# A change to a kernel

A Trainium2 kernel in raw Bass. Each change is traced through the code before it is run; then its result is given, and at the end why.

## The inputs

From the reference program:

~~~python
kernel_name = 'mk_adaln_d1_jaxref_r4_8d4f0b'
~~~

The reference program's inputs, by name, type and shape:

~~~text
L0_attn_x: float32 [8, 512, 256]
L0_attn_Wq: float32 [256, 256]
L0_attn_bq: float32 [256]
L0_attn_Wk: float32 [256, 256]
L0_attn_bk: float32 [256]
L0_attn_Wv: float32 [256, 256]
L0_attn_bv: float32 [256]
L0_attn_Wo: float32 [256, 256]
L0_attn_bo: float32 [256]
L0_ffn_weight: float32 [256, 256]
L0_ffn_bias: float32 [256]
L0_c: float32 [8, 256]
L0_wmod: float32 [256, 1536]
~~~

## The kernel

This version passes the check below. Parts that the changes do not touch are left out, as marked.

~~~python
from contextlib import ExitStack
import concourse.bass as bass
from concourse import mybir
ALU = mybir.AluOpType
ACT = mybir.ActivationFunctionType
F32 = mybir.dt.float32
F32R = mybir.dt.float32r
BF16 = mybir.dt.bfloat16
F8 = mybir.dt.float8e4
AX_X = mybir.AxisListType.X
P = 128
HEADS = 16
# ... lines 13 to 18 left out
def adaln_block(nc, x, wq, bq, wk, bk, wv, bv, wo, bo, wf, bf, cond, wmod, out):
    B, L, D = x.shape
    NT = L // P
    NC = D // P
# ... lines 23 to 26 left out
    MODS = wmod.shape[1] // D
    assert P % DH == 0 and L == 512 and D == 256
    OFFS = [0]
    while 2 * max(OFFS[-1], 1) < L or OFFS[-1] == 0:
        OFFS.append(max(1, 2 * OFFS[-1]))
    NO = len(OFFS)
# ... lines 33 to 37 left out
    SHIFTED = [n for n in range(NO) if 0 < OFFS[n] < P]
# ... lines 39 to 42 left out
    GA, GB, CB, SB = range(4)
    NROWS = 4
    NSPLIT = 3
    NX1 = 3
    rows_dram = nc.dram_tensor("mod_rows", [B, NROWS, D], F32, kind="Internal")
    cols_dram = nc.dram_tensor("mod_cols", [B, P, 2 * NC], F32, kind="Internal")
    bias_dram = nc.dram_tensor("gated_biases", [B, NSPLIT, 2, D], BF16, kind="Internal")
    v_dram = nc.dram_tensor("v_rows", [2, P + L, D], F32, kind="Internal")
    bq_dram = nc.dram_tensor("q_bias_rows", [1, NSPLIT, D], BF16, kind="Internal")
    with ExitStack() as ctx:
        def sb(name, shape, dt=F32):
            return ctx.enter_context(nc.sbuf_tensor(name, shape, dt))
        def sem(name):
            return ctx.enter_context(nc.semaphore(name))
        ps01, ps23, ps45, ps67 = (ctx.enter_context(nc.psum_tensor(f"ps{i}", [P, 2, 512], F32)) for i in range(4))
        ident = sb("ident", [P, P])
# ... lines 59 to 62 left out
        ones3 = sb("ones3", [NSPLIT, L], BF16)
        w_raw = sb("w_raw", [P, 5, NC, D])
        wT = sb("wT", [P, 5, NC, D])
# ... lines 66 to 68 left out
        bias_q = sb("bias_q", [NSPLIT, D], BF16)
        wf_amax = sb("wf_amax", [P, NC * NB])
        wf_scale = sb("wf_scale", [P, NC * NB])
        wf_inv = sb("wf_inv", [P, NC * NB])
# ... lines 73 to 80 stand in the diff
        cols8 = sb("cols8", [P, B, 2 * NC])
        row_ga = sb("row_ga", [P, 1, D])
# ... lines 83 to 85 left out
        x_in = sb("x_in", [P, NT, D])
        x_norm = sb("x_norm", [P, NT, D])
        dump = sb("dump", [P, NT, D])
        hT = sb("hT", [P, NC, L])
        kT = sb("kT", [P, 2, NC, L])
# ... lines 91 to 94 left out
        v_shift = sb("v_shift", [P, len(SHIFTED), NT, D])
        v_mean = sb("v_mean", [P, NC])
        attnT = w_raw[:, 0:2, :, :].rearrange("p a c k -> p (a c k)").rearrange("p (c l) -> p c l", l=L)
        sum1, negmean1, sq1, var1, rstd1, shift1 = (sb(nm, [P, NT]) for nm in
                                                    ("sum1", "negmean1", "sq1", "var1", "rstd1", "shift1"))
        sum2, negmean2, sq2, var2, rstd2, shift2 = (sb(nm, [P, NT]) for nm in
# ... lines 101 to 103 left out
        prod = sb("prod", [P, NO, NC, L])
# ... lines 105 to 114 left out
        scores = ps67[:, :, :].rearrange("p k (t c) -> p (k t) c", c=TCOL)[:, :, 0:NS * HEADS].rearrange(
            "p t (s h) -> p t s h", h=HEADS)
        wo_g = sb("wo_g", [P, NC, D])
        wf_g = sb("wf_g", [P, NC, D])
# ... lines 119 to 125 stand in the diff
        q8 = sb("q8", [P, NT * D], F8)
        xd = zq[:, :].rearrange("p (t c) -> p t c", c=D)
        xdT = w_raw[:, 2:4, :, :].rearrange("p a c k -> p (a c k)").rearrange("p (c l) -> p c l", l=L)
        outb = sb("outb", [P, NT, D])
        cond_sb, cond_e, cond_r, silu = (h2[0:B, i, :] for i in range(NT))
        brow = zq[0:B, 0:2 * D].rearrange("b (i c) -> b i c", c=D)
        bq_row, bq_rest = (zq[0:1, i * D:i * D + D] for i in (2, 3))
        sgn, mag = outb[0:B, 0:2, :], outb[0:B, 2:4, :]
# ... lines 134 to 140 left out
        s_brow = sem("bias_rows_loaded")
        s_w_in = [sem(f"{nm}_loaded") for nm in ("wq", "wk", "wv", "wo", "wf")]
        s_wmod = [sem(f"wmod_{nm}_loaded") for nm in ("columns", "rows")]
        s_spill = sem("modulation_spilled")
        s_const = sem("constants_made")
        s_cset = sem("setup_dve_step")
        s_aset = sem("setup_act_step")
        s_pset = sem("setup_pe_step")
        s_wTe = sem("weights_transposed")
        s_split = sem("gated_biases_split")
        s_xin = sem("x_in_loaded")
# ... lines 152 to 157 left out
        s_xres = sem("x_res_loaded")
        s_out = sem("out_stored")
        s_ln1 = sem("layer_norm1_act_step")
        s_ln1d = sem("layer_norm1_dve_step")
        s_var1 = sem("layer_norm1_variance_ready")
        s_rs1 = sem("layer_norm1_pool_step")
        s_ln2 = sem("layer_norm2_act_step")
        s_ln2d = sem("layer_norm2_dve_step")
        s_var2 = sem("layer_norm2_variance_ready")
# ... lines 167 to 169 left out
        s_hT = sem("hT_ready")
        s_q = sem("q_in_psum")
        s_kp = sem("k_in_psum")
        s_k = sem("k_ready")
# ... lines 174 to 176 left out
        s_v = sem("v_ready")
        s_vpad = sem("v_rows_padded")
        s_vout = sem("v_rows_spilled")
        s_shift = [sem(f"v_shifted_by_{OFFS[n]}") for n in SHIFTED]
        s_prod = sem("qk_products_ready")
# ... lines 182 to 187 left out
        s_d = sem("scores_less_max")
# ... lines 189 to 212 left out
        CONST_SUM = 6 + 4 * NC
        CONST_ALL = CONST_SUM + NO + 1
        SETUP_COLS, SETUP_MOD, SETUP_ROWS, SETUP_WF = 6, 7, 14, 20
        NBQ, NGATED = 5, 5
        NLN1, NRS1, NLN2, NLN2D, NRS2 = 3, 2, 3, 3, 2
        NPOST = 3
        NSM = 5
        TILE = [(t // 2, (t % 2) * D) for t in range(NT)]
        LAST = B - 1
        STEPS = range(-3, LAST)
        TAIL = LAST - 3
# ... lines 224 to 236 left out
        def modulate(engine, ops, b):
            engine.wait_ge(s_rowm, 16 * b + 16)
            engine.wait_ge(s_x1n, b + 1)
            ops.tensor_tensor(x1_norm[:, :, :], x1_norm[:, :, :], rows_mod[:, 0:1, :].broadcast_to([P, NT, D]),
                              ALU.mult).then_inc(s_mod, 1)
# ... lines 242 to 244 left out
            ops.tensor_tensor(h2[:, :, :], x1_norm[:, :, :], rows_mod[:, 1:2, :].broadcast_to([P, NT, D]),
                              ALU.add).then_inc(s_h2, 1)
        block = ctx.enter_context(nc.Block())
        @block.sync
# ... lines 249 to 275 stand in the diff
                sp.wait_ge(s_xnorm, b)
                sp.dma_start(x_in[:, :, :], tokens(x[b])).then_inc(s_xin, 16)
            def load_cols(b):
                sp.wait_ge(s_hT, NC * b)
                sp.dma_start(cols[:, :], cols_dram.ap()[b]).then_inc(s_cols, 16)
            def load_rows_mod(b):
                if b > 0:
                    sp.wait_ge(s_h2, b)
                sp.dma_start(rows_mod[:, :, :], rows_dram.ap()[b, CB:SB + 1].partition_broadcast(P)).then_inc(s_rowm, 16)
            def load_row_gb(b):
                if b > 0:
                    sp.wait_ge(s_wfg, b)
                sp.dma_start(row_gb[:, :, :], rows_dram.ap()[b, GB:GB + 1].partition_broadcast(P)).then_inc(s_rowgb, 16)
            def load_row_ga(b):
                if b > 0:
                    sp.wait_ge(s_wog, b)
                sp.dma_start(row_ga[:, :, :], rows_dram.ap()[b, GA:GA + 1].partition_broadcast(P)).then_inc(s_rowga, 16)
            def load_bias_att(b):
                if b > 0:
                    sp.wait_ge(s_yp, b)
                sp.dma_start(bias_att[:, :], bias_dram.ap()[b, :, 0]).then_inc(s_batt, 16)
            def load_bias_ffn(b):
                if b > 0:
                    sp.wait_ge(s_ffp, 2 * b)
                sp.dma_start(bias_ffn[:, :], bias_dram.ap()[b, :, 1]).then_inc(s_bffn, 16)
            def load_x_res(b):
                sp.wait_ge(s_x1, b)
                sp.dma_start(x_res[:, :, :], tokens(x[b])).then_inc(s_xres, 16)
            def spill_v(b):
                sp.wait_ge(s_v, NC * (b + 1))
                sp.dma_start(tokens(v_dram.ap()[b % 2, P:]), v_base[:, b % 2, :, :]).then_inc(s_vout, 16)
                sp.wait_ge(s_vout, 16 * b + 16)
            def shift_v(b, n):
                i = SHIFTED.index(n)
                if b > 0:
                    sp.wait_ge(s_pv, NO * (b - 1) + n + 1)
                first = P - OFFS[n]
                sp.dma_start(v_shift[:, i, :, :],
                             tokens(v_dram.ap()[b % 2, first:first + L])).then_inc(s_shift[i], 16)
            def store(b):
                sp.wait_ge(s_outb, 2 * b + 2)
                sp.dma_start(tokens(out[b]), outb[:, :, :]).then_inc(s_out, 16)
            def store_last(half_):
                sp.wait_ge(s_outb, 2 * LAST + half_ + 1)
                t = slice(2 * half_, 2 * half_ + 2)
                sp.dma_start(tokens(out[LAST])[:, t, :], outb[:, t, :]).then_inc(s_out, 16)
            sp.wait_ge(s_cset, SETUP_COLS)
            sp.dma_start(cols_dram.ap().rearrange("b p k -> p b k"), cols8[:, :, :]).then_inc(s_spill, 16)
# ... lines 324 to 349 stand in the diff
                if has(b - 2):
                    load_rows_mod(b - 1)
                if has(b - 3):
                    load_row_gb(b - 2)
                spill_v(b + 1)
                shift_v(b + 1, 1)
                shift_v(b + 1, 2)
                if has(b + 3):
                    load_cols(b + 3)
                shift_v(b + 1, 3)
                if has(b - 1):
# ... lines 361 to 372 stand in the diff
            load_row_gb(LAST - 2)
            load_bias_att(LAST)
            load_x_res(LAST)
            load_bias_ffn(LAST - 2)
            store(LAST - 3)
            load_row_gb(LAST - 1)
# ... lines 379 to 386 left out
            sp.wait_ge(s_out, 16 * (B + 1))
        @block.gpsimd
        def _(pool):
            nc.gpsimd.memset(ident[:, :], 0.0).then_inc(s_const, 1)
            pool.wait_ge(s_const, 1)
# ... lines 392 to 426 left out
            def gate_projection(b):
                pool.wait_ge(s_rowga, 16 * b + 16)
                if b == 0:
                    pool.wait_ge(s_wTe, 4)
                else:
                    pool.wait_ge(s_yp, b)
                nc.gpsimd.tensor_tensor(wo_g[:, :, :], wT[:, 3, :, :],
                                        row_ga[:, :, :].broadcast_to([P, NC, D]), ALU.mult).then_inc(s_wog, 1)
# ... lines 435 to 442 left out
            def rstd_before(b):
# ... lines 444 to 446 left out
                nc.gpsimd.tensor_tensor(rstd1[:, :], var1[:, :], minus_half[:, :], ALU.pow).then_inc(s_rs1, 1)
                pool.wait_ge(s_rs1, NRS1 * b + 1)
                nc.gpsimd.tensor_tensor(shift1[:, :], negmean1[:, :], rstd1[:, :], ALU.mult).then_inc(s_rs1, 1)
            def rstd_after(b):
                pool.wait_ge(s_var2, b + 1)
                nc.gpsimd.tensor_tensor(rstd2[:, :], var2[:, :], minus_half[:, :], ALU.pow).then_inc(s_rs2, 1)
                pool.wait_ge(s_rs2, NRS2 * b + 1)
                nc.gpsimd.tensor_tensor(shift2[:, :], negmean2[:, :], rstd2[:, :], ALU.mult).then_inc(s_rs2, 1)
            def add(b, n):
# ... lines 456 to 459 left out
                dst = pv_buf[:, b % 2, t:NT, :]
                nc.gpsimd.tensor_tensor(dst, dst, ring(b, n)[:, t:NT, :], ALU.add).then_inc(s_add, 1)
            def add_last(n):
                pool.wait_ge(s_pv, NO * LAST + n + 1)
                if n > LAST_POOL[0]:
                    pool.wait_ge(s_add, NADD * LAST + LAST_POOL.index(n))
# ... lines 466 to 473 stand in the diff
                    gate_ffn(b - 3)
                if has(b):
                    add(b, 1)
                    add(b, 2)
                    add(b, 3)
                    add(b, 4)
# ... lines 480 to 486 stand in the diff
                    rstd_after(b - 1)
                if has(b):
                    add(b, 7)
                    add(b, 8)
                    add(b, 9)
# ... lines 492 to 504 left out
        def _(pe):
            pe.wait_ge(s_const, 3)
            pe.wait_ge(s_cset, 3)
# ... lines 508 to 521 stand in the diff
                if i == 3:
                    pe.wait_ge(s_wTe, 3)
                if i == 4:
                    pe.wait_ge(s_cset, SETUP_WF)
                    pe.wait_ge(s_x1, 1)
                ps = (ps01, ps67, ps45, ps45, ps67)[i]
                for k in range(NC):
                    for c in range(NC):
                        mm = nc.tensor.transpose(ps[:, k, P * c:P * c + P], w_raw[:, i, c, P * k:P * k + P],
                                                 ident[:, :])
                mm.then_inc(s_pset, 1)
            weight_transposes(1)
# ... lines 534 to 572 stand in the diff
                    pe.wait_ge(s_const, 6)
# ... lines 574 to 584 stand in the diff
                if b == 0:
                    pe.wait_ge(s_wTe, 3)
                    pe.wait_ge(s_k, NC)
                else:
                    pe.wait_ge(s_s, 2 * b)
                    pe.wait_ge(s_k, NC * (b + 1))
                for k2 in (1, 0):
                    for t in (2 * k2, 2 * k2 + 1):
                        col = TILE[t][1]
                        for k in range(NC):
                            mm = nc.tensor.matmul(ps23[:, k2, col:col + D], h_cen[:, k, P * t:P * t + P],
                                                  wT[:, 2, k, :], start=(t % 2 == 0 and k == 0),
                                                  stop=(t % 2 == 1 and k == NC - 1), skip_group_check=True)
                    mm.then_inc(s_vp, 1)
            def v_means(b):
                pe.wait_ge(s_hT, NC * (b + 1))
                if b == LAST:
                    pe.wait_ge(s_x1, LAST)
                else:
                    pe.wait_ge(s_d, b + 2)
                if has(b - 2) and b + 1 < LAST:
                    pe.wait_ge(s_xdT, b - 1)
                for c in range(NC):
                    for k in range(NC):
                        mm = nc.tensor.matmul(ps67[:, 0, c:c + 1], wT[:, 2, k, P * c:P * c + P],
                                              h_sum[:, b % 4, k:k + 1], start=(k == 0), stop=(k == NC - 1))
                mm.then_inc(s_vmp, 1)
            def attention_transposes(b):
# ... lines 613 to 617 left out
                for t in range(NT):
                    for c in range(NC):
                        mm = nc.tensor.transpose(ps67[:, c, P * t:P * t + P], pv_buf[:, b % 2, t, P * c:P * c + P],
                                                 ident[:, :])
                mm.then_inc(s_attp, 1)
            def head_sums(b, which):
                pe.wait_ge(s_prod, NO * b + max(SETS[which]) + 1)
# ... lines 625 to 631 stand in the diff
                if which < 2:
                    for c in range(NC):
                        for g, n in enumerate(SETS[which]):
                            mm = nc.tensor.matmul(ps23[32 * g:32 * g + 32, 1, :], sel_sum[:, which, c, :],
                                                  prod[:, n, c, :], start=(c == 0 and which == 0),
# ... lines 637 to 643 stand in the diff
                    for c in range(NC):
                        for i, n in enumerate(SETS[which]):
                            g = 2 * c + i
                            mm = nc.tensor.matmul(ps23[32 * g:32 * g + 32, 0, :], sel_sum[:, 0, c, :],
                                                  prod[:, n, c, :], start=True, stop=True, skip_group_check=True)
                if which:
# ... lines 650 to 659 stand in the diff
                    pe.wait_ge(s_x1, b - 1)
                if has(b - 4):
                    pe.wait_ge(s_outb, 2 * (b - 3))
                for t in range(NT):
                    col = TCOL * (t % 2)
                    nc.tensor.transpose(ps67[:, t // 2, col:col + P], s_sb[:, P * t:P * t + P], ident[:, :])
                for t in range(NT):
                    col = TCOL * (t % 2) + P
                    mm = nc.tensor.matmul(ps67[:, t // 2, col:col + P // 2], s2_sb[:, P * t:P * t + P], fold[:, :],
                                          start=True, stop=True, skip_group_check=True)
                mm.then_inc(s_T, 1)
            def project(b):
# ... lines 672 to 677 left out
                for t in range(NT):
                    k2, col = TILE[t]
                    for k in range(NC):
                        mm = nc.tensor.matmul(ps67[:, k2, col:col + D], attnT[:, k, P * t:P * t + P],
                                              wo_g[:, k, :], start=False, stop=(t % 2 == 1 and k == NC - 1))
                mm.then_inc(s_yp, 1)
            def xd_transposes(b):
# ... lines 685 to 692 left out
                for t in range(NT):
                    for c in range(NC):
                        mm = nc.tensor.transpose(ps[:, c, P * t:P * t + P], xd[:, t, P * c:P * c + P], ident[:, :])
                mm.then_inc(s_xdTp, 1)
            def ffn(b, half_):
                ps = ps67 if b < TAIL else ps23
                if half_ == 0:
# ... lines 700 to 703 left out
                    else:
                        pe.wait_ge(s_s, 2 * B)
# ... lines 706 to 709 left out
                for t in (2 * half_, 2 * half_ + 1):
                    col = TILE[t][1]
                    for k in range(NC):
                        mm = nc.tensor.matmul(ps[:, half_, col:col + D], xdT[:, k, P * t:P * t + P], wf_g[:, k, :],
                                              start=False, stop=(t % 2 == 1 and k == NC - 1))
# ... lines 715 to 723 stand in the diff
                if pre:
                    v_rows(b + 1)
# ... lines 726 to 728 left out
                if ahead:
                    h_transposes(b + 2, 1)
# ... lines 731 to 740 stand in the diff
                if pre:
                    head_sums(b + 1, 0)
# ... lines 743 to 745 left out
                if pre:
# ... lines 747 to 771 left out
        def _(act):
            act.wait_ge(s_cond, 16)
            nc.scalar.activation(cond_e[:, :], cond_sb[:, :], ACT.Exp, scale=-1.0).then_inc(s_aset, 1)
            act.wait_ge(s_pset, 1)
            nc.scalar.activation(siluT[:, :, :], ps23[:, 0, 0:NC * B].rearrange("p (k b) -> p k b", b=B),
                                 ACT.Copy).then_inc(s_aset, 1)
            def evacuate_weight(i):
                act.wait_ge(s_pset, (4, 3, 6, 8, 9)[i])
                ps = (ps01, ps67, ps45, ps45, ps67)[i]
                nc.scalar.activation(wT[:, i, :, :], ps[:, :, 0:D], ACT.Copy).then_inc(s_wTe, 1)
            def norm(src, dst, rstd, shift, done):
                for t in range(NT):
                    ins = nc.scalar.activation(dst[:, t, :], src[:, t, :], ACT.Identity,
                                               scale=rstd[:, t:t + 1], bias=shift[:, t:t + 1])
                ins.then_inc(done, 1)
            def sums_before(b):
                act.wait_ge(s_xin, 16 * b + 16)
                for t in range(NT):
# ... lines 790 to 804 stand in the diff
                if b > 0:
                    act.wait_ge(s_hTp, b)
                norm(x_in, x_norm, rstd1, shift1, s_xnorm)
            def sums_after(b):
                act.wait_ge(s_x1, b + 1)
                for t in range(NT):
                    ins = nc.scalar.activation(dump[:, t, :], x1[:, b % NX1, t, :], ACT.Identity,
                                               accum_out=sum2[:, t:t + 1])
                ins.then_inc(s_ln2, 1)
            def squares_after(b):
# ... lines 815 to 817 left out
                nc.scalar.activation(negmean2[:, :], sum2[:, :], ACT.Copy, scale=-1.0 / D).then_inc(s_ln2, 1)
                act.wait_ge(s_ln2, NLN2 * b + 2)
                for t in range(NT):
                    ins = nc.scalar.activation(dump[:, t, :], x1[:, b % NX1, t, :], ACT.Square,
                                               bias=negmean2[:, t:t + 1], accum_out=sq2[:, t:t + 1])
                ins.then_inc(s_ln2, 1)
                act.wait_ge(s_ln2, NLN2 * b + 3)
                nc.scalar.activation(var2[:, :], sq2[:, :], ACT.Copy, scale=1.0 / D, bias=LN_EPS).then_inc(s_var2, 1)
# ... lines 826 to 830 left out
            def h_modulated(b, c):
                act.wait_ge(s_hTp, NC * (b + 1) - c)
                if b == 0:
                    act.wait_ge(s_cset, SETUP_COLS)
                    mod_cols = cols8[:, 0, :]
                else:
                    act.wait_ge(s_cols, 16 * b)
# ... lines 838 to 844 stand in the diff
                act.wait_ge(s_hT, NC * (b + 1))
                if b > 0:
                    act.wait_ge(s_vp, NC * b)
                    act.wait_ge(s_hcen, b)
                nc.scalar.activation(h_off[:, :], h_sum[:, b % 4, :], ACT.Copy, scale=-1.0 / L).then_inc(s_hoff, 1)
                act.wait_ge(s_hoff, b + 1)
                for c in range(NC):
                    ins = nc.scalar.activation(h_cen[:, c, :], hT[:, c, :], ACT.Identity, bias=h_off[:, c:c + 1])
                ins.then_inc(s_hcen, 1)
            def evacuate_k(b, j):
                act.wait_ge(s_kp, NC * (b + 1) - j)
                if b > 1:
                    act.wait_ge(s_prod, NO * (b - 1))
                nc.scalar.activation(kT[:, b % 2, j, :], ps23[:, j, :], ACT.Identity,
                                     bias=bias_cols[:, j:j + 1]).then_inc(s_k, 1)
# ... lines 860 to 866 left out
            def evacuate_attention(b):
# ... lines 868 to 878 left out
                for c in range(NC):
                    ins = nc.scalar.activation(attnT[:, c, :], ps67[:, c, :], ACT.Identity, bias=v_mean[:, c:c + 1])
                ins.then_inc(s_att, 1)
            def evacuate_xd(b):
# ... lines 883 to 885 left out
                ps = ps67 if b < TAIL else ps01
                for c in range(NC):
                    ins = nc.scalar.activation(xdT[:, c, :], ps[:, c, :], ACT.Copy)
                ins.then_inc(s_xdT, 1)
            def quantised(b):
                act.wait_ge(s_const, 3)
# ... lines 892 to 894 left out
                nc.scalar.activation(q8[:, :], zq[:, :], ACT.Identity, bias=tie[:, 0:1],
                                     saturate=False).then_inc(s_q8, 1)
            def exps(b):
                act.wait_ge(s_max, b + 1)
                nc.scalar.activation(em[:, :, :], mx0[:, :, :], ACT.Exp, scale=-INV_SCALE).then_inc(s_em, 1)
                act.wait_ge(s_d, b + 1)
# ... lines 901 to 922 stand in the diff
                if has(b - 3):
                    quantised(b - 3)
                if main:
                    exps(b)
                if b == 0:
                    evacuate_k(1, 1)
# ... lines 929 to 949 left out
                if b == 1:
                    evacuate_weight(4)
# ... lines 952 to 954 left out
                if b >= 0:
                    act.wait_ge(s_T, b + 1)
# ... lines 957 to 962 stand in the diff
            exps(LAST)
            evacuate_xd(LAST - 3)
# ... lines 965 to 977 left out
        def _(dve):
            def chain(s, per, b):
                k = [0]
                def link(ins):
                    k[0] += 1
# ... lines 983 to 990 stand in the diff
                nc.vector.tensor_tensor(mean2[:, :], stats2[:, :, 1], stats2[:, :, 4], ALU.add)
                nc.vector.tensor_tensor(diff2[:, :], stats2[:, :, 1], stats2[:, :, 4], ALU.subtract)
                link(nc.vector.tensor_tensor(var[:, :], stats2[:, :, 2], stats2[:, :, 5], ALU.add))
                nc.vector.tensor_scalar(negmean[:, :], mean2[:, :], -0.5, None, ALU.mult)
                nc.vector.tensor_scalar(var[:, :], var[:, :], 1.0 / D, LN_EPS, ALU.mult, ALU.add)
                link(nc.vector.scalar_tensor_tensor(out=diff2[:, :], in0=diff2[:, :], scalar=0.25, in1=diff2[:, :],
                                                    op0=ALU.mult, op1=ALU.mult))
                nc.vector.tensor_tensor(var[:, :], var[:, :], diff2[:, :], ALU.add).then_inc(done, 1)
                assert k[0] == NLN2D
            link, k = chain(s_cset, 0, 0)
            dve.wait_ge(s_aset, 1)
# ... lines 1002 to 1007 stand in the diff
            linkq(nc.vector.tensor_tensor(bq_rest[:, :], bq_row[:, :], bq_split[:, 0, :], ALU.subtract))
            linkq(nc.vector.tensor_copy(bq_split[:, 1, :], bq_rest[:, :]))
# ... lines 1010 to 1021 stand in the diff
            assert k[0] == SETUP_COLS
            def setup_rows():
# ... lines 1024 to 1038 stand in the diff
                link(nc.vector.tensor_tensor(gated8[:, :, :], rows8[:, GA:GB + 1, :], brow[:, :, :], ALU.mult))
                assert k[0] == SETUP_ROWS
            def setup_ffn_weight():
                link, k = chain(s_cset, 0, 0)
                k[0] = SETUP_ROWS
                dve.wait_ge(s_w_in[4], 16)
                dve.wait_ge(s_const, 3)
                wf_b = w_raw[:, 4, :, :].rearrange("p c (g k) -> p (c g) k", k=BLOCK)
                wf_qb = wf_q[:, :].rearrange("p (g k) -> p g k", k=BLOCK)
                link(nc.vector.tensor_reduce(wf_amax[:, :], wf_b, AX_X, ALU.max, apply_absolute_value=True))
                link(nc.vector.tensor_scalar(wf_scale[:, :], wf_amax[:, :], TO_E4M3 / FP6_MAX, TO_E4M3 * MX_EPS,
                                             ALU.mult, ALU.max))
                link(nc.vector.reciprocal(wf_inv[:, :], wf_scale[:, :]))
                link(nc.vector.tensor_tensor(wf_b, wf_b, over(wf_inv[:, :], BLOCK), ALU.mult))
                link(nc.vector.tensor_scalar(wf_q[:, :], w_raw[:, 4, :, :].rearrange("p c k -> p (c k)"), TIE_DOWN,
# ... lines 1054 to 1062 stand in the diff
                o = OFFS[n]
                nc.vector.tensor_tensor(prod[:, n, :, o:L], ps01[:, :, o:L], kT[:, b % 2, :, 0:L - o],
                                        ALU.mult).then_inc(s_prod, 1)
            def residual(b):
                dve.wait_ge(s_yp, b + 1)
                dve.wait_ge(s_xres, 16 * b + 16)
                nc.vector.tensor_tensor(x1[:, b % NX1], by_token(ps67), x_res[:, :, :], ALU.add).then_inc(s_x1, 1)
            def block_maxima(b):
                link, k = chain(s_post, NPOST, b)
# ... lines 1072 to 1123 left out
            def pv_product(b, n):
# ... lines 1125 to 1141 left out
                else:
                    if NADD * b + n > NRING:
                        dve.wait_ge(s_add, NADD * b + n - NRING)
                    dst = ring(b, n)
# ... lines 1146 to 1152 left out
                nc.vector.tensor_tensor(dst[:, t:NT, :].rearrange("p t (h e) -> p t h e", e=DH),
                                        v_n.rearrange("p t (h e) -> p t h e", e=DH), weights,
                                        ALU.mult).then_inc(s_pv, 1)
            def add_last(n):
# ... lines 1157 to 1161 left out
                dst = pv_buf[:, LAST % 2, t:NT, :]
                nc.vector.tensor_tensor(dst, dst, ring(LAST, n)[:, t:NT, :], ALU.add).then_inc(s_addl, 1)
            def merge_last():
                dve.wait_ge(s_addl, len(LAST_DVE))
# ... lines 1166 to 1172 stand in the diff
                        for n in ns:
                            qk_product(b + 1, n)
# ... lines 1175 to 1210 left out
                pv(7)
                pv(8)
# ... lines 1213 to 1219 stand in the diff
            softmax_weights(LAST)
            pv_product(LAST, 0)
# ... lines 1222 to 1242 left out
            block_maxima(LAST - 1)
            quantise(LAST - 1)
# ... lines 1245 to 1251 stand in the diff
            modulate(dve, nc.vector, LAST)
            block_maxima(LAST)
# ... lines 1254 to 1275 left out
~~~

## The check

Each version is built for the chip and then run in the instruction-level simulator with its race detector on. The run must end, and the outputs must be finite and agree with the reference within bounds. A version can fail by a data race, a semaphore race, a deadlock, NaN or inf, wrong values, a read of memory that it has not written, or a refusal by the build. The simulator fills memory that was never written with NaN and refuses most reads of bytes that still belong to an earlier tile.

## Change 1, to the kernel above

~~~diff
--- before.py
+++ after.py
@@ -73,8 +73,9 @@
         wf_q = sb("wf_q", [P, NC * D], F8)
         siluT = sb("siluT", [P, NC, B])
         pv_buf = sb("pv_buf", [P, RING + NRING, NT, D])
-        wmod_sb = pv_buf[:, 0:3, :, :].rearrange("p a t c -> p (a t c)").rearrange("p (k n) -> p k n", k=NC)
-        mod = pv_buf[0:B, 3:5, :, :].rearrange("p a t c -> p (a t c)")[:, 0:MODS * D].rearrange("b (m n) -> b m n", n=D)
+        n_cols, n_rows = 2 * D, (MODS - 2) * D
+        wmod_cols = pv_buf[:, 0, :, :].rearrange("p t c -> p (t c)").rearrange("p (k n) -> p k n", k=NC)
+        mod_cols = pv_buf[0:B, 1, 0:2, :]
         split8 = sb("split8", [B, NSPLIT, 2, D], BF16)
         bias_att = sb("bias_att", [NSPLIT, D], BF16)
         bias_ffn = sb("bias_ffn", [NSPLIT, D], BF16)
@@ -119,7 +120,9 @@
         x_res = sb("x_res", [P, NT, D])
         x1 = sb("x1", [P, NX1, NT, D])
         rows8 = x1[0:B, NX1 - 1, :, :]
+        wmod_rows = x1[:, 0:2, :, :].rearrange("p a t c -> p (a t c)").rearrange("p (k n) -> p k n", k=NC)
         x1_norm = sb("x1_norm", [P, NT, D])
+        mod_rows = x1_norm[0:B, :, :]
         h2 = sb("h2", [P, NT, D])
         mx_scale = sb("mx_scale", [P, NT * NB])
         zq = sb("zq", [P, NT * D])
@@ -249,27 +252,30 @@
         def _(sp):
             def tokens(ap):
                 return ap.rearrange("(t p) c -> p t c", p=P)
+            sp.dma_start(x_in[:, :, :], tokens(x[0])).then_inc(s_xin, 16)
             sp.dma_start(cond_sb[:, :], cond).then_inc(s_cond, 16)
             sp.dma_start(bq_row[:, :], bq.rearrange("(o c) -> o c", o=1)).then_inc(s_bqrow, 16)
             for i, bias in enumerate((bk, bv)):
                 sp.dma_start(bias_rows[NC * i:NC * i + NC, :], bias.rearrange("(c p) -> c p", p=P)).then_inc(s_small, 16)
             wmod_v = wmod.rearrange("(k p) n -> p k n", p=P)
-            n_cols = 2 * D
-            sp.dma_start(wmod_sb[:, :, 0:n_cols], wmod_v[:, :, 0:n_cols]).then_inc(s_wmod[0], 16)
-            sp.dma_start(x_in[:, :, :], tokens(x[0])).then_inc(s_xin, 16)
+            sp.dma_start(wmod_cols[:, :, :], wmod_v[:, :, 0:n_cols]).then_inc(s_wmod[0], 16)
             def weight(i):
                 v = (wq, wk, wv, wo, wf)[i]
                 sp.dma_start(w_raw[:, i, :, :], v.rearrange("(c p) k -> p c k", p=P)).then_inc(s_w_in[i], 16)
             for i in (1, 0, 2):
                 weight(i)
-            sp.dma_start(wmod_sb[:, :, n_cols:], wmod_v[:, :, n_cols:]).then_inc(s_wmod[1], 16)
             sp.wait_ge(s_bqs, NBQ)
             sp.dma_start(bq_dram.ap(), bq_split[:, :, :]).then_inc(s_bqout, 16)
             weight(3)
-            weight(4)
-            sp.dma_start(brow[:, 0, :], bo.partition_broadcast(B)).then_inc(s_brow, 16)
-            sp.dma_start(brow[:, 1, :], bf.partition_broadcast(B)).then_inc(s_brow, 16)
-            sp.dma_start(x_res[:, :, :], tokens(x[0])).then_inc(s_xres, 16)
+            sp.wait_ge(s_const, CONST_ALL)
+            for i in range(2):
+                sp.dma_start(v_dram.ap()[i, 0:P], v_shift[:, 0, 0, :]).then_inc(s_vpad, 16)
+            def load_rest():
+                weight(4)
+                sp.dma_start(wmod_rows[:, :, :], wmod_v[:, :, n_cols:]).then_inc(s_wmod[1], 16)
+                sp.dma_start(brow[:, 0, :], bo.partition_broadcast(B)).then_inc(s_brow, 16)
+                sp.dma_start(brow[:, 1, :], bf.partition_broadcast(B)).then_inc(s_brow, 16)
+                sp.dma_start(x_res[:, :, :], tokens(x[0])).then_inc(s_xres, 16)
             sp.wait_ge(s_bqout, 16)
             sp.dma_start(bias_q[:, :], bq_dram.ap()[0]).then_inc(s_bq, 16)
             def load_x(b):
@@ -324,26 +330,27 @@
             load_x(1)
             sp.wait_ge(s_spill, 16)
             sp.dma_start(cols[:, :], cols_dram.ap()[1]).then_inc(s_cols, 16)
+            load_rest()
             load_x(2)
+            sp.wait_ge(s_vpad, 32)
+            spill_v(0)
+            for n in SHIFTED[:4]:
+                shift_v(0, n)
             load_cols(2)
-            sp.wait_ge(s_const, CONST_ALL)
-            for i in range(2):
-                sp.dma_start(v_dram.ap()[i, 0:P], v_shift[:, 0, 0, :]).then_inc(s_vpad, 16)
-            spill_v(0)
-            sp.wait_ge(s_vpad, 32)
-            for n in SHIFTED:
+            for n in SHIFTED[4:]:
                 shift_v(0, n)
-            sp.wait_ge(s_cset, SETUP_ROWS)
-            sp.dma_start(rows_dram.ap(), rows8[:, :, :]).then_inc(s_spill, 16)
-            sp.wait_ge(s_spill, 32)
-            load_row_ga(0)
-            load_rows_mod(0)
-            load_row_gb(0)
-            sp.wait_ge(s_split, NGATED)
-            sp.dma_start(bias_dram.ap(), split8[:, :, :, :]).then_inc(s_spill, 16)
-            sp.wait_ge(s_spill, 48)
-            load_bias_att(0)
-            load_bias_ffn(0)
+            def spill_rows():
+                sp.wait_ge(s_cset, SETUP_ROWS)
+                sp.dma_start(rows_dram.ap(), rows8[:, :, :]).then_inc(s_spill, 16)
+                sp.wait_ge(s_spill, 32)
+                load_row_ga(0)
+                load_rows_mod(0)
+                load_row_gb(0)
+                sp.wait_ge(s_split, NGATED)
+                sp.dma_start(bias_dram.ap(), split8[:, :, :, :]).then_inc(s_spill, 16)
+                sp.wait_ge(s_spill, 48)
+                load_bias_att(0)
+                load_bias_ffn(0)
             for b in range(LAST):
                 if has(b + 3):
                     load_x(b + 3)
@@ -361,12 +368,16 @@
                     load_bias_att(b)
                     load_x_res(b)
                 shift_v(b + 1, 4)
-                load_row_ga(b + 1)
+                if b > 0:
+                    load_row_ga(b + 1)
                 shift_v(b + 1, 5)
                 shift_v(b + 1, 6)
                 if has(b - 3):
                     load_bias_ffn(b - 2)
                 shift_v(b + 1, 7)
+                if b == 0:
+                    spill_rows()
+                    load_row_ga(1)
                 if has(b - 3):
                     store(b - 3)
             load_rows_mod(LAST - 1)
@@ -466,8 +477,9 @@
                 dst = pv_buf[:, 1 - LAST % 2]
                 nc.gpsimd.tensor_tensor(dst, dst, ring(LAST, n), ALU.add).then_inc(s_add, 1)
             for b in STEPS:
-                if b == 0:
+                if b == 1:
                     split_gated_biases()
+                    gate_projection(0)
                 if has(b - 2) and b - 2 != LAST:
                     modulate(pool, nc.gpsimd, b - 2)
                 if has(b - 3):
@@ -480,7 +492,8 @@
                 if has(b + 3):
                     rstd_before(b + 3)
                 if has(b):
-                    gate_projection(b)
+                    if b > 0:
+                        gate_projection(b)
                     add(b, 5)
                     add(b, 6)
                 if has(b - 1):
@@ -508,14 +521,14 @@
             for k in range(NC):
                 mm = nc.tensor.transpose(ps23[:, 0, B * k:B * k + B], silu[:, P * k:P * k + P], ident[0:B, 0:B])
             mm.then_inc(s_pset, 1)
-            def modulation(dst, j):
+            def modulation(dst, w, j):
                 for k in range(NC):
-                    mm = nc.tensor.matmul(dst, siluT[:, k, :], wmod_sb[:, k, 512 * j:512 * j + 512],
+                    mm = nc.tensor.matmul(dst, siluT[:, k, :], w[:, k, 512 * j:512 * j + 512],
                                           start=(k == 0), stop=(k == NC - 1))
                 return mm
             pe.wait_ge(s_aset, 2)
             pe.wait_ge(s_wmod[0], 16)
-            modulation(ps45[0:B, 0, :], 0).then_inc(s_pset, 1)
+            modulation(ps45[0:B, 0, :], wmod_cols, 0).then_inc(s_pset, 1)
             def weight_transposes(i):
                 if i < 4:
                     pe.wait_ge(s_w_in[i], 16)
@@ -534,39 +547,42 @@
             weight_transposes(0)
             pe.wait_ge(s_cset, 5)
             for j in range(2 * NC):
-                mm = nc.tensor.transpose(ps23[:, 1, B * j:B * j + B], mod[:, j // NC, P * (j % NC):P * (j % NC) + P],
+                mm = nc.tensor.transpose(ps23[:, 1, B * j:B * j + B], mod_cols[:, j // NC, P * (j % NC):P * (j % NC) + P],
                                          ident[0:B, 0:B])
             pe.wait_ge(s_small, 32)
             mm = nc.tensor.transpose(ps23[:, 1, 64:64 + 2 * NC], bias_rows[:, :], ident[0:2 * NC, 0:2 * NC])
             mm.then_inc(s_pset, 1)
             def other_modulation():
                 pe.wait_ge(s_wmod[1], 16)
-                pe.wait_ge(s_wTe, 2)
-                modulation(ps67[0:B, 0, :], 1)
-                modulation(ps67[0:B, 1, :], 2).then_inc(s_pset, 1)
+                pe.wait_ge(s_d, 1)
+                modulation(ps67[0:B, 0, :], wmod_rows, 0)
+                modulation(ps67[0:B, 1, :], wmod_rows, 1).then_inc(s_pset, 1)
             weight_transposes(2)
             def h_transposes(b, c):
                 if c == 1:
                     pe.wait_ge(s_xnorm, b + 1)
                 if b == 0:
                     pe.wait_ge(s_cset, SETUP_COLS)
+                elif b == 1:
+                    pe.wait_ge(s_wTe, 3)
                 else:
                     pe.wait_ge(s_v, NC * b - c)
+                ps = ps45 if b == 1 else ps23
                 for t in range(NT):
-                    mm = nc.tensor.transpose(ps23[:, c, P * t:P * t + P], x_norm[:, t, P * c:P * c + P], ident[:, :])
+                    mm = nc.tensor.transpose(ps[:, c, P * t:P * t + P], x_norm[:, t, P * c:P * c + P], ident[:, :])
                 mm.then_inc(s_hTp, 1)
             def k_rows(b, j):
                 if j == 1:
-                    pe.wait_ge(s_hT, NC * (b + 1))
                     if b == 0:
                         pe.wait_ge(s_wTe, 1)
                     if b == 1:
                         pe.wait_ge(s_s, 2)
-                for k in range(NC):
+                for k in (1, 0):
+                    pe.wait_ge(s_hT, NC * (b + 1) - k)
                     mm = nc.tensor.matmul(ps23[:, j, :], wT[:, 1, k, P * j:P * j + P], hT[:, k, :],
-                                          start=(k == 0), stop=(k == NC - 1))
+                                          start=(k == 1), stop=(k == 0))
                 mm.then_inc(s_kp, 1)
-            def q_rows(b):
+            def q_rows(b, j):
                 if b == 0:
                     pe.wait_ge(s_wTe, 2)
                     pe.wait_ge(s_bq, 16)
@@ -574,11 +590,10 @@
                 else:
                     pe.wait_ge(s_prod, NO * b)
                 pe.wait_ge(s_hT, NC * (b + 1))
-                for j in range(NC):
-                    nc.tensor.matmul(ps01[:, j, :], bias_q[:, P * j:P * j + P], ones3[:, :], start=True, stop=False)
-                    for k in range(NC):
-                        mm = nc.tensor.matmul(ps01[:, j, :], wT[:, 0, k, P * j:P * j + P], hT[:, k, :],
-                                              start=False, stop=(k == NC - 1))
+                nc.tensor.matmul(ps01[:, j, :], bias_q[:, P * j:P * j + P], ones3[:, :], start=True, stop=False)
+                for k in range(NC):
+                    mm = nc.tensor.matmul(ps01[:, j, :], wT[:, 0, k, P * j:P * j + P], hT[:, k, :],
+                                          start=False, stop=(k == NC - 1))
                 mm.then_inc(s_q, 1)
             def v_rows(b):
                 pe.wait_ge(s_hcen, b + 1)
@@ -625,7 +640,7 @@
                 if which == 0:
                     if b == 0:
                         pe.wait_ge(s_const, CONST_ALL)
-                        pe.wait_ge(s_hT, NC + 1)
+                        pe.wait_ge(s_v, 1)
                     else:
                         pe.wait_ge(s_k, min(NC * (b + 1) + 1, NC * B))
                         pe.wait_ge(s_v, NC * b + 1)
@@ -637,7 +652,7 @@
                                                   stop=(c == NC - 1 and which == 1), skip_group_check=True)
                 else:
                     if b == 0:
-                        pe.wait_ge(s_hT, 2 * NC)
+                        pe.wait_ge(s_v, NC)
                     else:
                         pe.wait_ge(s_k, NC * upto(b + 2))
                         pe.wait_ge(s_v, NC * (b + 1))
@@ -650,10 +665,10 @@
                     mm.then_inc(s_sp, 1)
             def scores_by_token(b):
                 pe.wait_ge(s_s, 2 * b + 2)
-                if b == 0:
+                if b > 0:
+                    pe.wait_ge(s_d, b)
+                if b == 1:
                     pe.wait_ge(s_cset, SETUP_MOD)
-                else:
-                    pe.wait_ge(s_d, b)
                 if b == 2:
                     pe.wait_ge(s_wTe, 5)
                 if has(b - 2):
@@ -715,9 +730,10 @@
                 mm.then_inc(s_ffp, 1)
             for b in STEPS:
                 main, pre, ahead, post = has(b), has(b + 1), has(b + 2), has(b - 3)
-                if pre:
-                    q_rows(b + 1)
-                if b == -1:
+                if pre and b >= 0:
+                    q_rows(b + 1, 0)
+                    q_rows(b + 1, 1)
+                if b == 0:
                     other_modulation()
                 if post:
                     xd_transposes(b - 3)
@@ -731,10 +747,16 @@
                     h_transposes(b + 2, 0)
                 if has(b - 1):
                     project(b - 1)
-                if ahead and b != -1:
+                if b == -2:
+                    k_rows(0, 1)
+                    q_rows(0, 1)
+                    k_rows(0, 0)
+                    q_rows(0, 0)
+                if ahead and b >= 0:
                     k_rows(b + 2, 1)
                     k_rows(b + 2, 0)
                 if b == -1:
+                    pe.wait_ge(s_hT, 2 * NC)
                     weight_transposes(3)
                 if b == 1:
                     weight_transposes(4)
@@ -790,15 +812,15 @@
                     ins = nc.scalar.activation(dump[:, t, :], x_in[:, t, :], ACT.Identity, accum_out=sum1[:, t:t + 1])
                 ins.then_inc(s_ln1, 1)
             def squares_before(b):
-                act.wait_ge(s_ln1, NLN1 * (b - 1) + 1)
+                act.wait_ge(s_ln1, NLN1 * (b - 3) + 1)
                 act.wait_ge(s_rs1, NRS1 * b)
                 nc.scalar.activation(negmean1[:, :], sum1[:, :], ACT.Copy, scale=-1.0 / D).then_inc(s_ln1, 1)
-                act.wait_ge(s_ln1, NLN1 * (b - 1) + 2)
+                act.wait_ge(s_ln1, NLN1 * (b - 3) + 2)
                 for t in range(NT):
                     ins = nc.scalar.activation(dump[:, t, :], x_in[:, t, :], ACT.Square, bias=negmean1[:, t:t + 1],
                                                accum_out=sq1[:, t:t + 1])
                 ins.then_inc(s_ln1, 1)
-                act.wait_ge(s_ln1, NLN1 * (b - 1) + 3)
+                act.wait_ge(s_ln1, NLN1 * (b - 3) + 3)
                 nc.scalar.activation(var1[:, :], sq1[:, :], ACT.Copy, scale=1.0 / D, bias=LN_EPS).then_inc(s_var1, 1)
             def norm_before(b):
                 act.wait_ge(s_rs1, NRS1 * (b + 1))
@@ -838,7 +860,8 @@
                     mod_cols = cols
                 if has(b - 4):
                     act.wait_ge(s_vmp, b - 3)
-                nc.scalar.activation(hT[:, c, :], ps23[:, c, :], ACT.Identity, scale=mod_cols[:, NC + c:NC + c + 1],
+                ps = ps45 if b == 1 else ps23
+                nc.scalar.activation(hT[:, c, :], ps[:, c, :], ACT.Identity, scale=mod_cols[:, NC + c:NC + c + 1],
                                      bias=mod_cols[:, c:c + 1],
                                      accum_out=h_sum[:, b % 4, c:c + 1]).then_inc(s_hT, 1)
             def centre_h(b):
@@ -901,22 +924,17 @@
                 nc.scalar.activation(w, d[:, :, :, :], ACT.Exp, scale=INV_SCALE).then_inc(s_e, 1)
             norm_before(0)
             evacuate_weight(1)
-            evacuate_weight(0)
             h_modulated(0, 1)
             h_modulated(0, 0)
+            evacuate_weight(0)
+            evacuate_k(0, 1)
             evacuate_weight(2)
-            evacuate_k(0, 1)
+            centre_h(0)
             evacuate_k(0, 0)
-            centre_h(0)
-            sums_before(1)
-            squares_before(1)
             norm_before(1)
             evacuate_v(0)
             h_modulated(1, 1)
             h_modulated(1, 0)
-            centre_h(1)
-            sums_before(2)
-            squares_before(2)
             evacuate_weight(3)
             for b in range(-1, LAST):
                 main, ahead, norm1 = has(b), has(b + 2) and b >= 0, has(b + 3) and b >= 0
@@ -957,6 +975,8 @@
                 nc.scalar.activation(s_sb[:, :], ps23[:, 1, :], ACT.Copy).then_inc(s_s, 1)
                 act.wait_ge(s_sp, 2 * (b + 1) + 2)
                 nc.scalar.activation(s2_sb[:, :], ps23[:, 0, :], ACT.Copy).then_inc(s_s, 1)
+                if b == -1:
+                    centre_h(1)
                 if has(b - 1):
                     norm_after(b - 1)
             quantised(LAST - 3)
@@ -983,8 +1003,8 @@
                     ins.then_inc(s, 1)
                     dve.wait_ge(s, per * b + k[0])
                 return link, k
-            def variance(src, negmean, var, step, done):
-                link, k = chain(step, 0, 0)
+            def variance(i, src, negmean, var, step, done):
+                link, k = chain(step, NLN2D, i)
                 for t in range(NT):
                     nc.vector.bn_stats(stats2[:, t, :], src[:, t, :])
                 link(nc.vector.engine_nop())
@@ -1002,6 +1022,12 @@
             link(nc.vector.tensor_scalar(cond_e[:, :], cond_e[:, :], 1.0, None, ALU.add))
             link(nc.vector.reciprocal(cond_r[:, :], cond_e[:, :]))
             link(nc.vector.tensor_tensor(silu[:, :], cond_sb[:, :], cond_r[:, :], ALU.mult))
+            def variance_before(b):
+                dve.wait_ge(s_xin, 16 * b + 16)
+                if b > 0:
+                    dve.wait_ge(s_rs1, NRS1 * b)
+                variance(b, x_in, negmean1, var1, s_ln1d, s_var1)
+            variance_before(0)
             linkq, kq = chain(s_bqs, 0, 0)
             dve.wait_ge(s_bqrow, 16)
             linkq(nc.vector.tensor_copy(bq_split[:, 0, :], bq_row[:, :]))
@@ -1010,12 +1036,9 @@
             linkq(nc.vector.tensor_tensor(bq_rest[:, :], bq_rest[:, :], bq_split[:, 1, :], ALU.subtract))
             linkq(nc.vector.tensor_copy(bq_split[:, 2, :], bq_rest[:, :]))
             assert kq[0] == NBQ
-            dve.wait_ge(s_xin, 16)
-            variance(x_in, negmean1, var1, s_ln1d, s_var1)
             dve.wait_ge(s_pset, 2)
-            mod_flat = mod[:, :, :].rearrange("b m n -> b (m n)")
-            link(nc.vector.tensor_copy(mod_flat[:, 0:2 * D], ps45[0:B, 0, :]))
-            link(nc.vector.tensor_scalar(mod[:, 1, :], mod[:, 1, :], 1.0, None, ALU.add))
+            link(nc.vector.tensor_copy(mod_cols[:, :, :], ps45[0:B, 0, :].rearrange("b (m n) -> b m n", n=D)))
+            link(nc.vector.tensor_scalar(mod_cols[:, 1, :], mod_cols[:, 1, :], 1.0, None, ALU.add))
             dve.wait_ge(s_pset, 5)
             nc.vector.tensor_copy(bias_cols[:, :], ps23[:, 1, 64:64 + 2 * NC])
             link(nc.vector.tensor_copy(cols8[:, :, :], ps23[:, 1, 0:2 * NC * B].rearrange("p (j b) -> p b j", b=B)))
@@ -1024,15 +1047,15 @@
                 link, k = chain(s_cset, 0, 0)
                 k[0] = SETUP_COLS
                 dve.wait_ge(s_pset, 7)
-                link(nc.vector.tensor_copy(mod_flat[:, 2 * D:], ps67[0:B, :, :].rearrange("b k n -> b (k n)")))
+                link(nc.vector.tensor_copy(mod_rows.rearrange("b m n -> b (m n)"), ps67[0:B, :, :].rearrange("b k n -> b (k n)")))
                 assert k[0] == SETUP_MOD
-                for i, m in enumerate((2, 5)):
-                    nc.vector.tensor_scalar(sgn[:, i, :], mod[:, m, :], 0.0, 2.0, ALU.is_ge, ALU.mult)
-                    link(nc.vector.tensor_scalar(mag[:, i, :], mod[:, m, :], -1.0, None, ALU.mult))
-                    link(nc.vector.scalar_tensor_tensor(out=mag[:, i, :], in0=mod[:, m, :], scalar=0.25,
+                for i, m in enumerate((0, 3)):
+                    nc.vector.tensor_scalar(sgn[:, i, :], mod_rows[:, m, :], 0.0, 2.0, ALU.is_ge, ALU.mult)
+                    link(nc.vector.tensor_scalar(mag[:, i, :], mod_rows[:, m, :], -1.0, None, ALU.mult))
+                    link(nc.vector.scalar_tensor_tensor(out=mag[:, i, :], in0=mod_rows[:, m, :], scalar=0.25,
                                                         in1=mag[:, i, :], op0=ALU.max, op1=ALU.max))
-                nc.vector.tensor_scalar(rows8[:, CB, :], mod[:, 4, :], 1.0, None, ALU.add)
-                link(nc.vector.tensor_copy(rows8[:, SB, :], mod[:, 3, :]))
+                nc.vector.tensor_scalar(rows8[:, CB, :], mod_rows[:, 2, :], 1.0, None, ALU.add)
+                link(nc.vector.tensor_copy(rows8[:, SB, :], mod_rows[:, 1, :]))
                 link(nc.vector.scalar_tensor_tensor(out=rows8[:, GA:GB + 1, :], in0=sgn[:, :, :], scalar=-1.0,
                                                     in1=mag[:, :, :], op0=ALU.add, op1=ALU.mult))
                 dve.wait_ge(s_brow, 32)
@@ -1054,9 +1077,16 @@
                                              None, ALU.add, saturate=False))
                 link(nc.vector.tensor_tensor(wf_b, wf_qb, over(wf_scale[:, :], BLOCK), ALU.mult))
                 assert k[0] == SETUP_WF
+            def first_qk_products(c):
+                dve.wait_ge(s_q, 2 - c)
+                dve.wait_ge(s_k, 2 - c)
+                for n, o in enumerate(OFFS):
+                    ins = nc.vector.tensor_tensor(prod[:, n, c, o:L], ps01[:, c, o:L], kT[:, 0, c, 0:L - o], ALU.mult)
+                    if c == 0:
+                        ins.then_inc(s_prod, 1)
             def qk_product(b, n):
                 if n == 0:
-                    dve.wait_ge(s_q, b + 1)
+                    dve.wait_ge(s_q, NC * (b + 1))
                     dve.wait_ge(s_k, NC * (b + 1))
                     if b > 0:
                         dve.wait_ge(s_sp, 2 * b)
@@ -1166,7 +1196,11 @@
                 dve.wait_ge(s_add, NADD * LAST + len(LAST_POOL))
                 dst = pv_buf[:, LAST % 2]
                 nc.vector.tensor_tensor(dst, dst, pv_buf[:, 1 - LAST % 2], ALU.add).then_inc(s_addl, 1)
-            for b in STEPS:
+            variance_before(1)
+            first_qk_products(1)
+            first_qk_products(0)
+            variance_before(2)
+            for b in range(LAST):
                 main, pre = has(b), has(b + 1)
                 def qk(*ns):
                     if pre:
@@ -1213,7 +1247,7 @@
                 pv(9)
                 if has(b - 2):
                     quantise(b - 2)
-                if b == -1:
+                if b == 0:
                     setup_rows()
             softmax_max(LAST)
             dequantise(LAST - 3)
@@ -1245,7 +1279,7 @@
             residual(LAST)
             dve.wait_ge(s_x1, B)
             dve.wait_ge(s_rs2, NRS2 * LAST)
-            variance(x1[:, LAST % NX1], negmean2, var2, s_ln2d, s_var2)
+            variance(0, x1[:, LAST % NX1], negmean2, var2, s_ln2d, s_var2)
             dequantise(LAST - 1)
             result(LAST - 2, 0)
             result(LAST - 2, 1)
~~~

### Trace

1. Hunks in order.
 - Buffers: `wmod_cols` is pv_buf slot 0 and `mod_cols` is slot 1; `wmod_rows` is x1 slots 0 and 1; `mod_rows` is x1_norm[0:B].
 - SP: x[0] loads first. The v_dram padding is earlier. `load_rest()` follows the spill of cols8. The row and bias spills move into b == 0, and `load_row_ga(1)` follows them.
 - Pool: `split_gated_biases` and `gate_projection(0)` move to b == 1.
 - PE: `modulation` takes a weight argument. `other_modulation` moves from b == -1 to b == 0 and waits on s_d. h_transposes(1) uses ps45. k_rows runs k = 1, 0. q_rows is split by j, so s_q counts 2 per b. k_rows/q_rows(0) are interleaved at b == -2. A wait on s_hT is added before `weight_transposes(3)`. The waits of head_sums(0) and scores_by_token change.
 - ACT: the setup order changes, statistics for batches 1 and 2 are gone, the s_ln1 base is b - 3, h_modulated(1) reads ps45, and centre_h(1) is later.
 - DVE: `variance` takes an index, with variance_before(0..2) and first_qk_products added. The loop starts at 0 and `setup_rows` moves to b == 0.

2. Shapes. MODS is 6, so n_rows = 1024 and n_cols = 512. `wmod_cols` needs 2 * 512 = 1024 elements, which is NT * D. `wmod_rows` needs 2 * 1024 = 2048, which is two x1 slots. `mod_rows` is [B, 4, 256], and the indices 0, 1, 2, 3 stand for the old 2, 3, 4, 5. All fit. Inside h_modulated, `mod_cols = cols8[:, 0, :]` is a local name and does not disturb the outer one.

3. Do the new aliases collide with their owners? x1 slot 0 is first written by residual(0), after `dve.wait_ge(s_yp, b + 1)`. project(0) belongs to PE trip b = 1, which follows other_modulation in b = 0. x1_norm is written from x1(0), again after s_yp 1. project(0) uses wo_g, whose making waits on s_rowga, which follows the spill after SETUP_ROWS. These are ordered.

4. Layer-norm counts. variance makes 3 links (nop, var add, diff2) and NLN2D is 3, so for i = 0, 1, 2 the waits are 1..3, 4..6 and 7..9. s_ln1 now starts at batch 3: sums_before(3) gives 1, `NLN1 * (b - 3) + 1` = 1, then 2 and 3. For i > 0, var1 is rewritten only after `dve.wait_ge(s_rs1, NRS1 * b)`, so Pool has finished reading it. The s_var1 increments pass from DVE (3 of them) to ACT only after s_rs1 >= 6. The counts hold.

5. PSUM in the new PE order. k_rows(0,1) waits for s_hT >= 1 before it writes ps23 bank 1. By then h_modulated(0,1) has read that bank, while h_modulated(0,0) reads bank 0. Its k = 0 matmul waits for s_hT 2, and k_rows(0,0) follows it. The start flag is at k == 1, the first issued. q_rows(0,1) writes ps01 after s_wTe 2, by which time weight 1 has left ps01. h_transposes(1) writes ps45 after s_wTe 3, by which time weight 2 has left it. weight_transposes(3) writes ps45 after s_hT 4. No bank is shared here without a wait.

6. s_q. first_qk_products(1) waits for 1 and (0) waits for 2. qk_product then waits for NC * (b + 1), which is 4 for b = 1. Products of c = 0 alone raise s_prod, NO in all. They come last on a FIFO engine, so the counter also covers c = 1.

7. Count of s_pset, since two of its incrementers changed places. In the kernel before:
 - silu transposes 1
 - modulation 2
 - weight_transposes(1) 3
 - weight_transposes(0) 4
 - column transposes 5
 - weight_transposes(2) 6
 - other_modulation (b = -1, start) 7
 - weight_transposes(3) (b = -1, later) 8
 - weight_transposes(4) (b = 1) 9

 This agrees with `act.wait_ge(s_pset, (4, 3, 6, 8, 9)[i])` and with `dve.wait_ge(s_pset, 7)` in setup_rows, so no unseen increment is missing.

8. The same count after the change. The first six are the same. At b = -1 there is `pe.wait_ge(s_hT, 2 * NC)` and `weight_transposes(3)`, which gives 7. At b = 0 `other_modulation()` gives 8. At b = 1 weight 4 gives 9. The tuple `(4, 3, 6, 8, 9)` lies outside every hunk, so ACT still waits for 8 in evacuate_weight(3).

9. Is 8 reachable while ACT stands there? ACT's order is norm_before(1), evacuate_v(0), h_modulated(1, 1), h_modulated(1, 0), `evacuate_weight(3)`, and only then `for b in range(-1, LAST)`. The eighth increment belongs to other_modulation, which first needs `pe.wait_ge(s_d, 1)`. s_d is raised for scores less their maximum of batch 0. Those scores are in ps67 (`scores = ps67...`), filled by scores_by_token(0), which begins with `pe.wait_ge(s_s, 2 * b + 2)`, i.e. s_s >= 2. The increments of s_s are on the s_sb and s2_sb copies inside ACT's loop, at trip b = -1, which is behind evacuate_weight(3).

10. The cycle is therefore: ACT waits for s_pset 8; PE raises it only after s_d 1; DVE raises s_d only after batch 0's scores; PE makes those only after s_s 2; ACT raises s_s only after its wait for s_pset 8. ACT's queue is strict FIFO, as the Trainium skill's PSUM page states, so the copy cannot overtake the wait. The placement of the scores_by_token call is left out. Wherever it stands it needs s_s 2, so PE blocks there or at s_d. The DVE softmax lines are left out too, but s_d of batch 0 has no other source of scores.

11. Another result of the swap: in setup_rows, `dve.wait_ge(s_pset, 7)` would be met by weight_transposes(3) rather than by the row modulation in ps67. That wait alone would no longer order the read of ps67 after the row modulation. It stands at the end of DVE trip b = 0, past the softmax of batch 0, so DVE does not get there.

12. Does anything fail before the stop? SP waits for CONST_ALL early, before `load_x(1)`. Most of Pool's constant code is left out, and nothing printed there depends on SP. The v_dram padding is read from v_shift slot 0, which shift_v(0, ·) rewrites only after `sp.wait_ge(s_vpad, 32)`. wmod_cols in pv_buf is consumed before any pv_product. brow and x_res are written before their readers, which come much later. No race is found in the prefix up to h_modulated(1, 0).

13. Weighing. The cycle in step 10 holds on every schedule, and comes before the mis-matched wait of step 11 could act. The forecast is a deadlock: ACT is stuck at evacuate_weight(3) on s_pset 8, with s_pset at 7.

Verdict before the run: it deadlocks (chance of passing: 3 in 100).

### Result

The version deadlocked.

~~~text
DeadlockException: Deadlock detected!
simulate(): machine quiescent with 33 timeline(s) still parked — deadlock:
  core 0 I-1919: parked on SemWait { wait: SyncWait { sync_type: semaphore, id: 118, ant_name: Some("setup_pe_step"), wait_mode: sem_ge_imm, wait_value: Some(8), wait_reg: None }, receive_overhead_ns: 8 }
  core 0 I-2658: parked on SemWait { wait: SyncWait { sync_type: semaphore, id: 160, ant_name: Some("scores_by_token"), wait_mode: sem_ge_imm, wait_value: Some(1), wait_reg: None }, receive_overhead_ns: 11 }
  core 0 I-398: parked on SemWait { wait: SyncWait { sync_type: semaphore, id: 167, ant_name: Some("pv_product_done"), wait_mode: sem_ge_imm, wait_value: Some(2), wait_reg: None }, receive_overhead_ns: 35 }
  core 0 I-865: parked on SemWait { wait: SyncWait { sync_type: semaphore, id: 159, ant_name: Some("scores_ready"), wait_mode: sem_ge_imm, wait_value: Some(2), wait_reg: None }, receive_overhead_ns: 29 }
[cut]
~~~

## Trying a fix

Steps 8 to 10 found it: the message's setup_pe_step wait for 8 is evacuate_weight(3), scores_ready 2 is PE's scores_by_token(0), and scores_by_token 1 is DVE's softmax. Moving other_modulation swapped increments 7 and 8, so both consumers' thresholds, step 11's included, must swap.

~~~diff
--- before.py
+++ after.py
@@ -799,5 +799,5 @@
                                  ACT.Copy).then_inc(s_aset, 1)
             def evacuate_weight(i):
-                act.wait_ge(s_pset, (4, 3, 6, 8, 9)[i])
+                act.wait_ge(s_pset, (4, 3, 6, 7, 9)[i])
                 ps = (ps01, ps67, ps45, ps45, ps67)[i]
                 nc.scalar.activation(wT[:, i, :, :], ps[:, :, 0:D], ACT.Copy).then_inc(s_wTe, 1)
@@ -1047,5 +1047,5 @@
                 link, k = chain(s_cset, 0, 0)
                 k[0] = SETUP_COLS
-                dve.wait_ge(s_pset, 7)
+                dve.wait_ge(s_pset, 8)
                 link(nc.vector.tensor_copy(mod_rows.rearrange("b m n -> b (m n)"), ps67[0:B, :, :].rearrange("b k n -> b (k n)")))
                 assert k[0] == SETUP_MOD
~~~

ACT now needs only weight_transposes(3), which waits for s_hT 4 and never for s_s, so the cycle opens. DVE's wait for 8 covers the row modulation, and its s_d 1 is raised earlier in DVE's order. The remaining risk is a second fault beyond the stop: the left-out call of setup_ffn_weight must follow the moved setup_rows, and the new aliases run for the first time. Chance of passing: 77 in 100.

The patched version passed the check.

The pass confirms that the swapped thresholds end the deadlock, and the check found no other fault; the patched version was not run on a chip. The patch cures and gives up nothing of the change. The hunk at `dve.wait_ge(s_pset, 7)` was not tested alone. Placing the PE and DVE waits guessed at left-out lines: `k_rows(1, 1)`, whose call is left out, also waits for `s_s` 2, so the parked wait need not be the one in `scores_by_token(0)`. "the new aliases run for the first time" is false for `wmod_cols` and `mod_cols`, which batch 0's `h_modulated` already needed.

## Why change 1 failed

The rule comes from the code: a count names a producer only by the order of increments. Before the change, `other_modulation` came ahead of `weight_transposes(3)` in the same PE trip, which protected both waits. The Trainium skill's hang page lists unsatisfiable semaphore waits as a cause of hangs, so a chip would hang too (not run).

The trace in hindsight. The forecast of the trace was right. Steps 7 to 10 decided it. Step 5 is false in "by which time weight 1 has left ps01": by `(ps01, ps67, ps45, ps45, ps67)[i]`, weight 0 uses ps01 and weight 1 uses ps67. ACT evacuates 1 and then 0, so `s_wTe` 2 does mean that ps01 is free, and the step's conclusion stands. The producer of `s_d` and the place of the `scores_by_token` call rested on left-out lines; the parked waits fit the cycle. The second fault, in step 11, is real by the code in so far as the old wait no longer names the row modulation; whether a left-out wait would still order the read is not shown (not run). It is absent from the patched version, whose pass also agrees with step 13's "s_pset at 7".

To carry over. When a change reorders blocks that increment one shared counting semaphore, renumber every increment in the new order and compare each wait on it, including waits outside the diff, for both a cycle and a wait met by the wrong producer.
